# A change to a kernel

A Trainium2 kernel in raw Bass. Each change is traced through the code before it is run; then its result is given, and at the end why.

## The inputs

From the reference program:

~~~python
kernel_name = 'mk_perceiver_d2_seqx_r8_ce5e40'
~~~

The reference program's inputs, by name, type and shape:

~~~text
x: float32 [8, 64, 256]
ctx_2048: float32 [8, 128, 256]
L0_xattn_Wq: float32 [256, 256]
L0_xattn_bq: float32 [256]
L0_xattn_Wkv: float32 [256, 512]
L0_xattn_bkv: float32 [512]
L0_xattn_Wp: float32 [256, 256]
L0_xattn_bp: float32 [256]
L0_attn_Wq: float32 [256, 2048]
L0_attn_Wk: float32 [256, 2048]
L0_attn_Wv: float32 [256, 2048]
L0_attn_Wo: float32 [2048, 256]
L0_attn_lambda_init: float32 [16]
L0_ffn_w_gate: float32 [256, 8]
L0_ffn_w_gate_up: float32 [8, 256, 256]
L0_ffn_w_down: float32 [8, 128, 256]
L0_ffn_w_sh_gate_up: float32 [256, 1024]
L0_ffn_w_sh_down: float32 [512, 256]
L1_xattn_q_w: float32 [256, 2048]
L1_xattn_q_b: float32 [2048]
L1_xattn_k_w: float32 [256, 2048]
L1_xattn_k_b: float32 [2048]
L1_xattn_v_w: float32 [256, 2048]
L1_xattn_v_b: float32 [2048]
L1_xattn_ki_w: float32 [256, 2048]
L1_xattn_ki_b: float32 [2048]
L1_xattn_vi_w: float32 [256, 2048]
L1_xattn_vi_b: float32 [2048]
L1_xattn_o_w: float32 [2048, 256]
L1_xattn_o_b: float32 [256]
L1_xattn_nq_s: float32 [2048]
L1_xattn_nkt_s: float32 [2048]
L1_xattn_nki_s: float32 [2048]
L1_attn_W_latent: float32 [256, 128]
L1_attn_b_latent: float32 [128]
L1_attn_W_d: float32 [256, 2048]
L1_attn_b_d: float32 [2048]
L1_attn_W_proj: float32 [2048, 256]
L1_attn_b_proj: float32 [256]
L1_ffn_Wg: float32 [8, 256]
L1_ffn_w1: float32 [8, 704, 256]
L1_ffn_w3: float32 [8, 704, 256]
L1_ffn_w2: float32 [8, 256, 704]
~~~

## The kernel

This version passes the check below. Parts that the changes do not touch are left out, as marked.

~~~python
from contextlib import ExitStack
import numpy as np
import concourse.bass as bass
from concourse import mybir
ALU = mybir.AluOpType
ACT = mybir.ActivationFunctionType
AX = mybir.AxisListType
F32 = mybir.dt.float32
F32R = mybir.dt.float32r
BF16 = mybir.dt.bfloat16
I16 = mybir.dt.int16
P = 128
D = 256
C2 = D // P
B, T = 8, 64
NT = B * T // P
NTOK = B * T
S = 128
NKT = B
H = 16
HD0 = 16
HW = 64
HD = 128
# ... lines 24 to 32 left out
VG = 4
# ... lines 34 to 36 left out
L1A = (60, 8, 512, 512)
L1F = (68, 44, 512, 256)
QB, KB, VB, NQ, NK, DB = 0, 16, 32, 48, 64, 80
LB, XVB = 96, 97
NVEC = 99
# ... lines 42 to 45 left out
class Count:
    def __init__(self, base):
        self.base, self.n = base, 0
    def up(self):
        self.n += 1
        return self.base + self.n
def build(nc, x_in, ctx_in, w_x0, w_l0a, w_l0f, w_l1p, w_l1x, w_l1a, w_l1f, gates, vecs, rows, ident_in, mask_in, rope_in, rotm_in, wl_in, out):
    with ExitStack() as top:
        def sem(name):
            return top.enter_context(nc.semaphore(name))
        def sb(name, shape, dt=F32, ctx=top):
            return ctx.enter_context(nc.sbuf_tensor(name, shape, dt))
        ps = top.enter_context(nc.psum_tensor("ps", [P, 8, 512], F32))
        x = sb("x", [P, NT, D])
        xn = sb("xn", [P, NT, D])
        xt_hi = sb("xt_hi", [P, C2, NTOK], F32R)
# ... lines 62 to 71 left out
        vec = sb("vec", [P, NVEC])
# ... lines 73 to 79 left out
        raw = sb("raw", [P, 2, 1024])
# ... lines 81 to 86 left out
        st, pr = soft[:, 0, :], soft[:, 1:3, :]
# ... lines 88 to 99 left out
        wl = sb("wl", [P, C2, HD])
        wl_hi = sb("wl_hi", [P, C2, HD], F32R)
        wl_lo = sb("wl_lo", [P, C2, HD], F32R)
# ... lines 103 to 107 left out
        a_loaded = [sem("a_loaded_0"), sem("a_loaded_1")]
        b_loaded = [sem("b_loaded_0"), sem("b_loaded_1")]
        a_hi, b_hi = sem("a_hi"), sem("b_hi")
        a_split, b_split = sem("a_split"), sem("b_split")
        a_used, b_used = sem("a_used"), sem("b_used")
        ln_step, ln_pow, ln_xn, ln_t, ln_hi, ln_lo = (sem(n) for n in ("ln_step", "ln_pow", "ln_xn", "ln_t", "ln_hi", "ln_lo"))
        x0 = {n: sem("x0_" + n) for n in (
            "wx_hi", "kb", "kbe", "wk_lo", "mm", "qe", "ke", "ve", "dve", "q1", "q2", "vr", "qrep", "kint", "kd", "k1", "kres", "k2", "krep", "idbf", "vti", "vi_t", "vi",
# ... lines 116 to 118 left out
        l0 = {n: sem("l0_" + n) for n in ("lam", "q", "v", "qe", "ke", "ve", "s", "se", "dve", "sh", "e", "d", "t", "te", "pv", "ohi", "olo")}
        ff = {n: sem("ff_" + n) for n in ("lg", "dve", "shift", "e", "comb", "ghi", "glo", "g", "sg", "h", "hhi", "hlo", "ev")}
        l1 = {n: sem("l1_" + n) for n in ("set", "sqq", "kst", "qst", "sqk", "acck", "accq", "accp", "ms", "var", "diag", "placed", "s", "se", "dve", "sh", "e", "p", "t", "te", "u", "uhi", "ulo", "ohi", "olo")}
        la = {n: sem("la_" + n) for n in ("whi", "wlo", "lt", "lte", "late", "rot", "dve", "kr", "krot", "q", "qe", "s", "se", "sh", "e", "p", "t", "te", "pv", "ohi", "olo")}
        x_ready = sem("x_ready")
        y_done = sem("y_done")
        stored = sem("stored")
        def mm3(o, a, b, start, stop, **kw):
            nc.tensor.matmul(o, a[0], b[0], start=start, stop=False, **kw)
            nc.tensor.matmul(o, a[0], b[1], start=False, stop=False, **kw)
            return nc.tensor.matmul(o, a[1], b[0], start=False, stop=stop, **kw)
        def xt(c, lo, n):
            return xt_hi[:, c, lo:lo + n], xt_lo[:, c, lo:lo + n]
        def wa(u, lo, n):
            return wa_hi[:, u, lo:lo + n], wa_lo[:, u, lo:lo + n]
# ... lines 134 to 139 stand in the diff
            u, a, cols = k % 2, stage[2], stage[2] + stage[3]
            old = not isinstance(n, int) or n >= 2
            if old:
                sp.wait_ge(a_split, n - 1)
                if first:
                    sp.wait_ge(b_split, n - 1)
            block_of = src[bass.ds(m, 1)].rearrange("a p m -> p (a m)")
            sp.dma_start(raw[:, u, 0:a], block_of[:, 0:a]).then_inc(a_loaded[u], 16)
            if old:
                sp.wait_ge(b_split, n - 1)
            sp.dma_start(raw[:, u, a:cols], block_of[:, a + skip:cols + skip]).then_inc(b_loaded[u], 16)
        def load_first(sp, src, stage, skip=0):
            for u in range(2):
                load_block(sp, stage[0] + u, u, u, src, stage, skip, stage is L1A)
        def load_rest(sp, src, stage):
            first, count = stage[0], stage[1]
# ... lines 156 to 161 stand in the diff
            heads = w_l0a[VG * g:VG * (g + 1), :, 4 * P:6 * P].rearrange("a p (c d) -> c p a d", c=C2)
            for c in range(C2):
                sp.dma_start(wv_raw[:, c, :].rearrange("p (a d) -> p a d", a=VG), heads[c]).then_inc(wv_loaded, 16)
        def load_heads(sp):
            a, cols = L0A[2], L0A[2] + L0A[3]
            load_values(sp, 1)
            for n in range(2, H + 2):
                if n < H:
                    sp.wait_ge(a_split, n - 1)
                    sp.dma_start(raw[:, n % 2, 0:a], w_l0a[n, :, 0:a]).then_inc(a_loaded[n % 2], 16)
                if n > 3:
                    sp.wait_ge(b_split, n - 3)
                    sp.dma_start(raw[:, n % 2, a:cols], w_l0a[n - 2, :, a + 2 * P:cols + 2 * P]).then_inc(b_loaded[n % 2], 16)
                if n % VG == 0 and n // VG + 1 < H // VG:
                    load_values(sp, n // VG + 1)
        def load_projections(sp):
            for j in range(2 * H):
                n, w, off = L1P[0] + j // 2, L1P[2], 0 if j >= H else L1P[2]
                split, loaded_ = (a_split, a_loaded) if j % 2 == 0 else (b_split, b_loaded)
                sp.wait_ge(split, n - 1)
                sp.dma_start(raw[:, n % 2, w * (j % 2):w * (j % 2 + 1)], w_l1p[j % H, :, off:off + w]).then_inc(loaded_[n % 2], 16)
        def hi_part(act, part, i, k, stage, stride=2):
            n, u = stride * i + k, k % 2
            old = not isinstance(n, int) or n >= 2
            cols = slice(0, stage[2]) if part == "a" else slice(stage[2], stage[2] + stage[3])
            dst, loaded_, done, used = (wa_hi, a_loaded, a_hi, a_used) if part == "a" else (wb_hi, b_loaded, b_hi, b_used)
            act.wait_ge(loaded_[u], 16 * ((stride // 2) * i + k // 2) + 16)
            if old:
                act.wait_ge(used, n - 1)
            nc.scalar.activation(dst[:, u, 0:cols.stop - cols.start], raw[:, u, cols], ACT.Copy).then_inc(done, 1)
        def lo_part(pool, part, i, k, stage, stride=2):
            n, u = stride * i + k, k % 2
            cols = slice(0, stage[2]) if part == "a" else slice(stage[2], stage[2] + stage[3])
            hi, lo, ready, done = (wa_hi, wa_lo, a_hi, a_split) if part == "a" else (wb_hi, wb_lo, b_hi, b_split)
            w = cols.stop - cols.start
            pool.wait_ge(ready, n + 1)
            nc.gpsimd.tensor_tensor(lo[:, u, 0:w], raw[:, u, cols], hi[:, u, 0:w].bitcast(F32), ALU.subtract).then_inc(done, 1)
        def next_part(f, eng, i, u, stage, following, lead=1):
            n = 2 * i + u + lead if isinstance(i, int) else 0
            if n < stage[1] or (n == stage[1] and following):
                f(eng, "a", i, stage[0] + u + lead, following if n == stage[1] else stage)
        def peeled(eng, count, step):
            for u in range(2):
                step(0, u)
            with eng.Fori(1, count // 2 - 1) as i:
                for u in range(2):
                    step(i, u)
            for u in range(2):
                step(count // 2 - 1, u)
        def lo_parts(pool, stage, following, lead=1):
            def step(i, u):
                lo_part(pool, "b", i, stage[0] + u, stage)
                next_part(lo_part, pool, i, u, stage, following, lead)
            peeled(pool, stage[1], step)
# ... lines 216 to 218 left out
        def ln_dve_stats(dve, n, k):
            c = Count(LNS * (2 * n + k))
# ... lines 221 to 228 left out
            nc.vector.tensor_scalar(vareps[:, 2 * k:2 * k + 2], mv[:, 2 * k:2 * k + 2, 1], 1e-5, None, ALU.add).then_inc(ln_step, 1)
        def ln_dve_norm(dve, n):
            for k in range(2):
                dve.wait_ge(ln_pow, 2 * n + k + 1)
                for t in half(k):
                    last = nc.vector.tensor_scalar(xn[:, t, :], x[:, t, :], mv[:, t, 0:1], rstd[:, t:t + 1], ALU.subtract, ALU.mult)
# ... lines 235 to 239 left out
        def ln_dve_split(dve, n):
            for j in range(2):
                bank, hi, lo = ln_views(j)
                dve.wait_ge(ln_hi, 2 * n + j + 1)
                nc.vector.tensor_tensor(lo, bank, hi.bitcast(F32), ALU.subtract).then_inc(ln_lo, 1)
# ... lines 245 to 260 left out
        def ln_act(act, n):
            for j in range(2):
                bank, hi, _ = ln_views(j)
                act.wait_ge(ln_t, 2 * n + j + 1)
                nc.scalar.activation(hi, bank, ACT.Copy).then_inc(ln_hi, 1)
        def twice(off):
            return row[:, off:off + D].unsqueeze(1).broadcast_to([1, 2, D])
        def y_start(off):
            src = twice(off) if off is not None else zero[:, :].broadcast_to([1, 512])
# ... lines 270 to 280 left out
        def close_y(dve, n, whole):
            for k in range(2):
                dve.wait_ge(*((y_done, n + 1) if k == 0 else whole))
                v = x[:, 2 * k:2 * k + 2, :].rearrange("p t d -> p (t d)")
                nc.vector.tensor_tensor(v, ps[:, 6 + k, :], v, ALU.add).then_inc(x_ready, 1)
# ... lines 286 to 351 left out
        qc = sb("qc", [P, B, 2, T], ctx=m4)
        qsn = sb("qsn", [P, B, 2, T], ctx=m4)
        lt = sb("lt", [P, NTOK], ctx=m4)
        lat = sb("lat", [P, NT, HD], ctx=m4)
        krot = sb("krot", [P, 2, NTOK], ctx=m4)
# ... lines 357 to 366 left out
        def setup_sync(sp):
# ... lines 368 to 374 left out
            for dst, src in ((vec, vecs), (mask, mask_in), (rope, rope_in), (gate, gates), (rotm, rotm_in), (wl, wl_in)):
                sp.dma_start(dst[:], src).then_inc(consts, 16)
        CONSTS = 6 * 16
        def clear_idle(eng, buf, signal):
            heads = buf[:, :, 0:H * HW].rearrange("p t (h w) -> p t h w", w=HW)
            eng.memset(heads[:, :, :, 3 * HD0:HW], 0.0).then_inc(signal, 1)
# ... lines 381 to 390 left out
        def l0x_pe_before(pe):
# ... lines 392 to 420 left out
            pe.wait_ge(ln_lo, 2)
# ... lines 422 to 433 left out
            pe.wait_ge(x0["qe"], 1)
# ... lines 435 to 447 left out
        def l0x_turn(pe, pair, part):
            if part:
                pe.wait_ge(x0["qkt"], 2 * pair + part)
# ... lines 451 to 458 left out
        def exists(i, n):
            return not isinstance(i, int) or n >= 0
# ... lines 461 to 501 left out
        def l0x_pool(pool):
# ... lines 503 to 508 left out
            nc.gpsimd.tensor_tensor(qv, qv, qr[:].unsqueeze(2).broadcast_to([P, NT * H, HD0]), ALU.mult).then_inc(x0["q2"], 1)
            pool.wait_ge(x0["vr"], 1)
            nc.gpsimd.tensor_tensor(flat(vti[:]), flat(vf[:]), rnd[:, :].broadcast_to([P, C2 * B * S]), ALU.subtract).then_inc(x0["vti"], 1)
        def l0x_pool_units(pool):
# ... lines 513 to 518 left out
            def bias(n):
# ... lines 520 to 523 left out
                nc.gpsimd.tensor_scalar(nb[:, b:b + 1], nm[:, b:b + 1], qs[:, col:col + 1], LN255, ALU.mult, ALU.add).then_inc(x0["nb"], 1)
# ... lines 525 to 539 left out
        def l0x_act(act):
# ... lines 541 to 552 left out
            def values(c):
                act.wait_ge(x0["mm"], (3, 5)[c])
                nc.scalar.activation(vf[:, c, :], flat(ps[:, VBANK[c][0]:VBANK[c][1], :]), ACT.Identity, bias=vec[:, XVB + c:XVB + c + 1]).then_inc(x0["ve"], 1)
            def key_part(r, j, src):
                dst = k_rep[:, 4 * j:4 * j + 4, 0:H * HW].rearrange("p t (h w) -> p t h w", w=HW)[:, :, :, r * HD0:(r + 1) * HD0]
                nc.scalar.activation(dst, src[:, 4 * j:4 * j + 4, :].rearrange("p t (h e) -> p t h e", e=HD0), ACT.Copy).then_inc(x0["k1"] if r == 0 else x0["k2"], 1)
# ... lines 559 to 561 left out
            nc.scalar.activation(flat(qf[:]), flat(ps[:, 0:2, :]), ACT.Copy, scale=0.25).then_inc(x0["qe"], 1)
# ... lines 563 to 569 left out
            def unit(n):
# ... lines 571 to 577 left out
                nc.scalar.activation(ei[:, n % RING, :], slot(n), ACT.Exp, bias=nb[:, n % 3:n % 3 + 1],
                                     scale=qs[:, col:col + 1], accum_out=sums[:, u, k:k + 1]).then_inc(x0["e"], 1)
# ... lines 580 to 583 left out
            for c in range(C2):
                act.wait_ge(x0["at_t"], c + 1)
                nc.scalar.activation(xt_hi[:, c, :], ps[:, 2 + c, :], ACT.Copy, scale=vs[:, c:c + 1]).then_inc(x0["at_hi"], 1)
            act.wait_ge(l0["lam"], 1)
            nc.scalar.activation(lam[:], ps[:, 1, 0:H], ACT.Exp, scale=-1.0).then_inc(l0["lam"], 1)
        def l0x_dve(dve):
            c = Count(0)
            step = x0["dve"]
# ... lines 592 to 605 left out
            def amax(src, s):
                nc.vector.tensor_reduce(s, src, AX.X, ALU.max, apply_absolute_value=True).then_inc(step, 1)
                c.up()
            def scale_of(s, r, sem_done):
                dve.wait_ge(step, c.base + c.n)
                nc.vector.tensor_scalar(s, s, 1.0 / 127.0, 1e-8, ALU.mult, ALU.max).then_inc(step, 1)
                dve.wait_ge(step, c.up())
                nc.vector.reciprocal(r, s).then_inc(sem_done, 1)
                if sem_done is step:
                    dve.wait_ge(step, c.up())
            def heads(ap, j):
# ... lines 617 to 619 left out
            for j in range(2):
                dve.wait_ge(x0["mm"], j + 1)
                dve.wait_ge(x0["kbe"], 1)
                nc.vector.tensor_tensor(kf[:, 4 * j:4 * j + 4, :], ps[:, 2 + 2 * j:4 + 2 * j, :].rearrange("p b (t d) -> p (b t) d", d=D),
                                        kb[:].unsqueeze(1).broadcast_to([P, 4, D]), ALU.add).then_inc(x0["ke"], 1)
# ... lines 625 to 629 left out
            for j in range(2):
                nc.vector.tensor_tensor(heads(kf, j), heads(kf, j), per_head(kr, j), ALU.mult).then_inc(step, 1)
                c.up()
            for j in range(2):
                dve.wait_ge(step, c.n - 1 + j)
                kj = kf[:, 4 * j:4 * j + 4, :].rearrange("p t d -> p (t d)")
                nc.vector.tensor_scalar(kj, kj, ROUND, ROUND, ALU.add, ALU.subtract).then_inc(x0["kint"], 1)
            for j in range(2):
                dve.wait_ge(x0["kint"], j + 1)
                nc.vector.tensor_tensor(heads(kf, j), heads(kf, j), per_head(ks, j), ALU.mult).then_inc(x0["kd"], 1)
            qv = qf[:].rearrange("p t (h e) -> p (t h) e", e=HD0)
            dve.wait_ge(x0["qe"], 1)
# ... lines 642 to 667 left out
            def turned(pair, part):
                cols = slice(PART * P * part, min(PART * P * (part + 1), NTOK + B * S))
                dve.wait_ge(x0["turn"], 2 * pair + part + 1)
                nc.vector.tensor_copy(qkt[:, pair % 2, cols], bank_bf(1)[:, 0:cols.stop - cols.start]).then_inc(x0["qkt"], 1)
# ... lines 672 to 697 left out
            for k in range(C2):
                dve.wait_ge(x0["at_hi"], k + 1)
                nc.vector.scalar_tensor_tensor(xt_lo[:, k, :], ps[:, 2 + k, :], vs[:, k:k + 1], xt_hi[:, k, :].bitcast(F32), ALU.mult, ALU.subtract).then_inc(x0["at_lo"], 1)
            lc = Count(0)
            dve.wait_ge(l0["lam"], 2)
            nc.vector.tensor_scalar(lam[:], lam[:], 1.0, None, ALU.add).then_inc(l0["dve"], 1)
# ... lines 704 to 706 left out
            nc.vector.tensor_scalar(lam[:], lam[:], -1.0, None, ALU.mult).then_inc(l0["dve"], 1)
# ... lines 708 to 727 left out
        def l0a_project(pe, h, u):
            pe.wait_ge(a_split, h + N1 + 1)
            for k, name in enumerate(("q", "k")):
# ... lines 731 to 734 left out
                last.then_inc(l0[name] if k == 0 else a_used, 1)
# ... lines 736 to 743 left out
        def l0a_pv(pe, h, u):
            pe.wait_ge(l0["te"], h + 1)
            pe.wait_ge(l0["ve"], VG * (h // VG + 1))
            if exists(h, h - 1):
                pe.wait_ge(l0["olo"], h)
# ... lines 749 to 754 left out
        def l0a_scores(pe, h, u):
            pe.wait_ge(l0["qe"], h + 1)
# ... lines 757 to 764 left out
        def l0a_out(pe, h, u, first=False, final=False):
            pe.wait_ge(l0["olo"], h + 1)
            pe.wait_ge(b_split, h + N1 + 1)
# ... lines 768 to 783 left out
        def l0a_pe(pe):
# ... lines 785 to 787 left out
            pe.wait_ge(ln_lo, 4)
# ... lines 789 to 818 left out
        def l0a_act(act):
# ... lines 820 to 824 left out
            def turned(h):
                act.wait_ge(l0["t"], h + 1)
                nc.scalar.activation(flat(ddt[:]), ps[:, 3, 0:2 * P], ACT.Copy).then_inc(l0["te"], 1)
            def after(h, u):
                act.wait_ge(l0["pv"], h + 1)
                if h >= 2:
                    act.wait_ge(b_used, h + N1 - 1)
                nc.scalar.activation(by_batch(ot_hi[:, u, 0, :]), banks45(), ACT.Copy).then_inc(l0["ohi"], 1)
            for h in range(H):
# ... lines 834 to 837 left out
                nc.scalar.activation(qh[:], ps[:, 0, :], ACT.Copy).then_inc(l0["qe"], 1)
                act.wait_ge(a_used, N1 + h + 1)
# ... lines 840 to 847 left out
                nc.scalar.activation(pr[:, u, :], st, ACT.Exp, scale=T ** -0.5).then_inc(l0["e"], 1)
# ... lines 849 to 863 left out
        def l0a_dve(dve):
# ... lines 865 to 870 left out
            def after(h, u):
                dve.wait_ge(l0["ohi"], h + 1)
                nc.vector.tensor_tensor(by_batch(ot_lo[:, u, 0, :]), banks45(), by_batch(ot_hi[:, u, 0, :]).bitcast(F32), ALU.subtract).then_inc(l0["olo"], 1)
# ... lines 874 to 878 left out
            def head(h, u):
# ... lines 880 to 884 left out
                nc.vector.tensor_tensor(st.rearrange("p (f g k) -> p f g k", f=2, g=4), ps[:, 0:2, 0:256].rearrange("p f (g k) -> p f g k", g=4),
                                        mask[:].unsqueeze(1).unsqueeze(1).broadcast_to([P, 2, 4, T]), ALU.add).then_inc(l0["se"], 1)
                dve.wait_ge(l0["se"], h + 1)
                nc.vector.tensor_reduce(mx[:], groups(st), AX.X, ALU.max).then_inc(l0["dve"], 1)
                dve.wait_ge(l0["dve"], c.up())
                nc.vector.tensor_tensor(groups(st), groups(st), wide(mx[:], 8, T), ALU.subtract).then_inc(l0["sh"], 1)
# ... lines 891 to 895 left out
                nc.vector.tensor_reduce(sm[:], groups(pr[:, u, :]), AX.X, ALU.add).then_inc(l0["dve"], 1)
# ... lines 897 to 899 left out
                nc.vector.tensor_scalar(rc[:, 4:8], rc[:, 4:8], lam[:, bass.ds(h, 1)], None, ALU.mult).then_inc(l0["dve"], 1)
                dve.wait_ge(l0["dve"], c.up())
                nc.vector.tensor_tensor(groups(pr[:, u, :]), groups(pr[:, u, :]), wide(rc[:], 8, T), ALU.mult).then_inc(l0["dve"], 1)
                dve.wait_ge(l0["dve"], c.up())
                assert c.n == STEPS0
                nc.vector.tensor_tensor(dd[:, u, :], pr[:, u, 0:256], pr[:, u, 256:512], ALU.add).then_inc(l0["d"], 1)
# ... lines 906 to 921 left out
        def route_dve(dve, k):
            c = Count(RSTEPS * k)
            step = ff["dve"]
            dve.wait_ge(ff["lg"], k + 1)
            nc.vector.memset(lg[:, :, 8:16], SENT)
            nc.vector.tensor_copy(lg[:, :, 0:8], ps[:, 6, 0:8 * NT].rearrange("p (t e) -> p t e", t=NT)).then_inc(step, 1)
            dve.wait_ge(step, c.up())
            for t in range(NT):
                last = nc.vector.max(top8[:, t, :], lg[:, t, :])
            last.then_inc(step, 1)
            dve.wait_ge(step, c.up())
            nc.vector.tensor_tensor(ssum[:], top8[:, :, 0], top8[:, :, 1], ALU.add).then_inc(step, 1)
            dve.wait_ge(step, c.up())
            nc.vector.scalar_tensor_tensor(sh[:], wide(ssum[:], NT, 8), -0.5, lg[:, :, 0:8], ALU.mult, ALU.add).then_inc(ff["shift"], 1)
            nc.vector.memset(top8[:, :, 2:8], SENT).then_inc(step, 1)
            dve.wait_ge(step, c.up())
            for t in range(NT):
                last = nc.vector.match_replace(rep[:, t, :], top8[:, t, :], lg[:, t, :], -SENT)
            last.then_inc(step, 1)
            dve.wait_ge(step, c.up())
            nc.vector.tensor_tensor(sel[:], rep[:, :, 0:8], lg[:, :, 0:8], ALU.not_equal).then_inc(step, 1)
            dve.wait_ge(step, c.up())
            assert c.n == RSTEPS
            dve.wait_ge(ff["e"], k + 1)
            nc.vector.tensor_scalar(sh[:], sh[:], 1.0, 0.5, ALU.add, ALU.mult).then_inc(ff["comb"], 1)
            dve.wait_ge(ff["comb"], 2 * k + 1)
            nc.vector.tensor_tensor(comb[:, 0:8, :].rearrange("p e t -> p t e"), sel[:], sh[:], ALU.mult).then_inc(ff["comb"], 1)
        def ffn_up(pe, n, m, u):
            pe.wait_ge(a_split, n + 1)
            if exists(m, m - 2):
                pe.wait_ge(ff["h"], m - 1)
            for k in range(2):
                for c in range(C2):
                    last = mm3(ps[:, 2 * u + k, :], wa(u, 2 * P * k + c * P, P), (xt_hi[:, c, :], xt_lo[:, c, :]), c == 0, c == 1)
                last.then_inc(ff["g"] if k == 0 else a_used, 1)
# ... lines 957 to 974 left out
        def ffn_dve(dve, n, m, u, old):
            dve.wait_ge(ff["sg"], m + 1)
            dve.wait_ge(a_used, n + 1)
            if exists(m, m - 2):
                dve.wait_ge(ff["hlo"], m - 1)
            nc.vector.tensor_tensor(hh[:, u, :], sg[:, u, :], ps[:, 2 * u + 1, :], ALU.mult).then_inc(ff["h"], 1)
# ... lines 981 to 995 left out
        def l0f_pe(pe):
            ln_pe(pe, 2)
            pe.wait_ge(ff["glo"], 1)
            pe.wait_ge(ln_lo, 6)
            def down(m, u):
                pe.wait_ge(ff["hlo"], m + 1)
                pe.wait_ge(b_split, m + N2 + 1)
                if exists(m, m - 2):
                    pe.wait_ge(ff["ev"], m - 1)
                ffn_down(m, u, 4 + 2 * u, 0, P, True, True, m is CH0 - 1).then_inc(b_used, 1)
# ... lines 1006 to 1104 left out
        def query_squares(act, m):
# ... lines 1106 to 1111 left out
            nc.scalar.activation(query_square(m), ps[:, QBANKS[m % 3], :], ACT.Square, bias=vec[:, QB + m:QB + m + 1]).then_inc(l1["sqq"], 1)
        def key_store(dve, m):
            bank = 2 + 2 * (m % 2)
            dve.wait_ge(used_of(m), block_of(m) + 1)
            nc.vector.tensor_scalar(row_of(kst, m), flat(ps[:, bank:bank + 2, :]), vec[:, KB + m:KB + m + 1], None, ALU.add).then_inc(l1["kst"], 1)
        def key_acc(dve, m):
# ... lines 1118 to 1120 left out
            else:
                nc.vector.tensor_tensor(acc[:, 0:1024], acc[:, 0:1024], sq[:, 0:1024], ALU.add).then_inc(l1["acck"], 1)
            dve.wait_ge(l1["acck"], m + 1)
        def query_store(dve, m):
            dve.wait_ge(l1["sqq"], m + 1)
            nc.vector.tensor_scalar(row_of(qst, m), ps[:, QBANKS[m % 3], :], vec[:, QB + m:QB + m + 1], nqk[:, m:m + 1], ALU.add, ALU.mult).then_inc(l1["qst"], 1)
# ... lines 1127 to 1161 left out
        def values_x(pe, h, u):
            pe.wait_ge(l1["ulo"], 2 * (h // 2) + 2)
            pe.wait_ge(a_split, h + NX + 1)
            if h >= 2:
                pe.wait_ge(l1["olo"], h - 1)
            for c in range(C2):
                last = mm3(ps[:, VALUE_BANK[u], :], wa(u, c * P, P), (u_hi[:, c, u, :], u_lo[:, c, u, :]), c == 0, c == 1)
            last.then_inc(a_used, 1)
        def out_x(pe, h, u):
            pe.wait_ge(l1["olo"], h + 1)
            pe.wait_ge(b_split, h + NX + 1)
            y_add(lambda t: (ot_hi[:, u, 0, t * P:(t + 1) * P], ot_lo[:, u, 0, t * P:(t + 1) * P]), wb(u, 0, D), False, h is H - 1).then_inc(b_used, 1)
# ... lines 1174 to 1179 left out
        def l1x_pe(pe):
# ... lines 1181 to 1186 left out
            pe.wait_ge(ln_lo, 8)
# ... lines 1188 to 1234 left out
        def l1x_pool(pool):
            ln_pool(pool, 3)
            nc.gpsimd.tensor_tensor(nqk[:], vec[:, NQ:NQ + H], vec[:, NK:NK + H], ALU.mult).then_inc(l1["set"], 1)
# ... lines 1238 to 1256 left out
        def l1x_act(act):
# ... lines 1258 to 1274 left out
            def turned(h, u):
                act.wait_ge(l1["t"], h + 1)
                if h >= 4:
                    act.wait_ge(l1["u"], 2 * (h // 2) - 2)
                nc.scalar.activation(ptx[:, h // 2 % 2, :, :, u * T:(u + 1) * T], ps[:, u, :].rearrange("p (g q t) -> p g q t", g=4, t=T), ACT.Copy).then_inc(l1["te"], 1)
            def mixed(pair, c):
                act.wait_ge(l1["u"], 2 * pair + c + 1)
                if pair:
                    act.wait_ge(a_used, NX + 2 * pair)
                nc.scalar.activation(by_pair(u_hi, c), mixed_in_bank(), ACT.Copy).then_inc(l1["uhi"], 1)
            def outs(h, u):
                act.wait_ge(a_used, h + NX + 1)
                if exists(h, h - 2):
                    act.wait_ge(b_used, h + NX - 1)
                nc.scalar.activation(ot_hi[:, u, 0, :], ps[:, VALUE_BANK[u], :], ACT.Identity, bias=vec[:, bass.ds(h + VB, 1)]).then_inc(l1["ohi"], 1)
# ... lines 1290 to 1292 left out
            def pair_step(n):
                some(exps, 2 * n + 4, 0)
                some(outs, 2 * n, 0)
                split_a(hi_part, act, 2 * n + 2)
                if within(2 * n + 2):
                    mixed(n + 1, 0)
                some(outs, 2 * n + 1, 1)
                some(exps, 2 * n + 5, 1)
                some(turned, 2 * n + 4, 0)
                split_a(hi_part, act, 2 * n + 3)
                split_b(hi_part, act, 2 * n + 2)
                if within(2 * n + 2):
                    mixed(n + 1, 1)
                some(turned, 2 * n + 5, 1)
                split_b(hi_part, act, 2 * n + 3)
# ... lines 1308 to 1310 left out
        def l1x_dve(dve):
# ... lines 1312 to 1320 left out
            def variance(cols, mean, n):
                dve.wait_ge(l1["ms"], n)
                nc.vector.tensor_scalar(rms[:, cols], mean, 1.0 / (H * HD), 1e-6, ALU.mult, ALU.add).then_inc(l1["var"], 1)
            for m in range(H):
# ... lines 1325 to 1331 left out
                if m == MS_AT + 3:
                    dve.wait_ge(l1["var"], 2)
                    nc.vector.tensor_tensor(acc[:, 0:1024].rearrange("p (t n) -> p t n", n=P), ident[:].unsqueeze(1).broadcast_to([P, NKT, P]),
                                            rms[:, 0:NKT].unsqueeze(2).broadcast_to([P, NKT, P]), ALU.mult).then_inc(l1["diag"], 1)
# ... lines 1336 to 1344 left out
            nc.vector.tensor_tensor(rk, rk, rms[:, NKT:NKT + NT].unsqueeze(2).broadcast_to([P, NT, S]), ALU.mult).then_inc(l1["placed"], 1)
            dve.wait_ge(l1["placed"], 2)
            def scores(m, u):
                c = Count(STEPS1 * m)
                dve.wait_ge(l1["s"], m + 1)
                nc.vector.tensor_tensor(st, ps[:, u, :], rk.rearrange("p g k -> p (g k)"), ALU.mult).then_inc(l1["se"], 1)
                dve.wait_ge(l1["se"], m + 1)
                nc.vector.tensor_reduce(mx[:, 4 * u:4 * u + 4], groups(st, 4), AX.X, ALU.max, negate=True).then_inc(l1["dve"], 1)
                dve.wait_ge(l1["dve"], c.up())
                nc.vector.tensor_scalar(mx[:, 4 * u:4 * u + 4], mx[:, 4 * u:4 * u + 4], HD ** -0.5, None, ALU.mult).then_inc(l1["sh"], 1)
            def weights(m, u):
                c = Count(STEPS1 * m + 1)
                dve.wait_ge(l1["e"], m + 1)
                nc.vector.reciprocal(rc[:, 0:4], sm[:, 4 * u:4 * u + 4]).then_inc(l1["dve"], 1)
                dve.wait_ge(l1["dve"], c.up())
                nc.vector.tensor_tensor(groups(pr[:, u, :], 4), groups(pr[:, u, :], 4), wide(rc[:, 0:4], 4, S), ALU.mult).then_inc(l1["p"], 1)
# ... lines 1361 to 1363 left out
            def outs(h, u):
                dve.wait_ge(l1["ohi"], h + 1)
                nc.vector.scalar_tensor_tensor(ot_lo[:, u, 0, :], ps[:, VALUE_BANK[u], :], vec[:, bass.ds(h + VB, 1)], ot_hi[:, u, 0, :].bitcast(F32), ALU.add, ALU.subtract).then_inc(l1["olo"], 1)
            def some(f, h, *rest):
                if within(h):
                    f(h, *rest)
            def pair_step(n):
                some(weights, 2 * n + 4, 0)
                some(outs, 2 * n, 0)
                some(scores, 2 * n + 5, 1)
                if within(2 * n + 2):
                    mixed(n + 1, 0)
                some(weights, 2 * n + 5, 1)
                some(outs, 2 * n + 1, 1)
                if within(2 * n + 2):
                    mixed(n + 1, 1)
                some(scores, 2 * n + 6, 0)
# ... lines 1381 to 1391 stand in the diff
                last.then_inc(la["q"] if a == 0 else a_used, 1)
        def l1a_scores(pe, j):
            pe.wait_ge(la["qe"], j + 1)
            if exists(j, j - 1):
                pe.wait_ge(la["se"], j)
            apart(pe)
            for b in range(B):
                cols = slice(b * T, (b + 1) * T)
                nc.tensor.matmul(ps[:, 3, cols], qc[:, b, :, :].rearrange("p a k -> p (a k)"), krot[:, 0, cols], start=True, stop=False)
                last = nc.tensor.matmul(ps[:, 3, cols], qsn[:, b, :, :].rearrange("p a k -> p (a k)"), krot[:, 1, cols], start=False, stop=True)
            last.then_inc(la["s"], 1)
        def l1a_turn(pe, j, u):
            pe.wait_ge(la["p"], j + 1)
            if exists(j, j - 1):
                pe.wait_ge(la["te"], j)
            for k in range(NT):
                last = nc.tensor.transpose(ps[:, 2, k * P:(k + 1) * P], pr[:, u, k * P:(k + 1) * P], ident[:])
            last.then_inc(la["t"], 1)
        def l1a_pv(pe, j, u):
            pe.wait_ge(la["te"], j + 1)
            if exists(j, j - 1):
                pe.wait_ge(la["olo"], j)
            apart(pe)
            for b in range(B):
                k0 = T * (b % 2)
                last = nc.tensor.matmul(ps[:, 4 + b % 2, (b // 2) * P:(b // 2 + 1) * P], lat[k0:k0 + T, b // 2, :], dtl[k0:k0 + T, b // 2, :], start=True, stop=True)
            last.then_inc(la["pv"], 1)
        def l1a_out_of(u, a, t):
            return ot_hi[:, u, a, t * P:(t + 1) * P], ot_lo[:, u, a, t * P:(t + 1) * P]
        def l1a_out(pe, j, u, a):
            if a == 0:
                pe.wait_ge(la["olo"], j + 1)
                pe.wait_ge(b_split, j + NA + 1)
# ... lines 1425 to 1472 stand in the diff
            last.then_inc(b_used, 1)
# ... lines 1474 to 1480 stand in the diff
            ln_act(act, 4)
            act.wait_ge(la["lt"], 1)
# ... lines 1483 to 1510 stand in the diff
            rc_, rs_ = (rope[:, k, :].unsqueeze(1).broadcast_to([P, B, T]) for k in range(2))
            def by(ap):
# ... lines 1513 to 1564 stand in the diff
            mid = CH1 // 2
            if m == mid:
                return [(0, 0, HALF, False, True), (1, HALF, P, True, False)]
            return [(0, 0, P, m == 0, False)] if m < mid else [(1, 0, P, False, m == CH1 - 1)]
        CHUNKS = 4 * CH1
        def l1f_pe(pe):
            ln_pe(pe, 5)
            pe.wait_ge(ln_lo, 12)
            def down(k):
                m, pair = CH0 + k, k // CH1
                pe.wait_ge(ff["hlo"], m + 1)
                pe.wait_ge(b_split, NF + k + 1)
                for e, r0, r1, first, final in experts_of(k % CH1):
                    if first:
# ... lines 1579 to 1581 left out
            for k in range(CHUNKS):
                ffn_up(pe, NF + k, CH0 + k, k % 2)
# ... lines 1584 to 1590 left out
        def l1f_pool(pool):
            ln_pool(pool, 5)
            lo_part(pool, "a", 0, NF + 1, L1F)
            for k in range(CHUNKS):
                lo_part(pool, "b", 0, NF + k, L1F)
                if k + 2 < CHUNKS:
                    lo_part(pool, "a", 0, NF + k + 2, L1F)
        def l1f_act(act):
            hi_part(act, "a", 0, NF + 1, L1F)
            load_table(act, ACT.Silu)
            ln_act(act, 5)
            for k in range(CHUNKS):
                m = CH0 + k
                ffn_act(act, m, k % 2)
                hi_part(act, "b", 0, NF + k, L1F)
                if k + 2 < CHUNKS:
                    hi_part(act, "a", 0, NF + k + 2, L1F)
                if k == 1:
                    route_act(act, 1)
                ffn_act_hi(act, m, k % 2, NF + k - 1)
        def l1f_dve(dve):
            ln_dve(dve, 5)
            for k in range(CHUNKS):
                ffn_dve(dve, NF + k, CH0 + k, k % 2, None)
# ... lines 1615 to 1617 left out
                if (k - 1) % CH1 == CH1 // 2 or (k and k % CH1 == 0):
                    e = 2 * (k // CH1) if k % CH1 else 2 * (k // CH1) - 1
                    ffn_add(dve, 4 + 2 * (e % 2), e, NF + k, e + CH0)
            ffn_add(dve, 6, E1 - 1, NF + CHUNKS, E1 - 1 + CH0)
        block = top.enter_context(nc.Block())
        @block.sync
        def _(sp):
            setup_sync(sp)
            for src, stage in zip((w_l0a, w_l0f, w_l1p, w_l1x, w_l1a, w_l1f)[:6], (L0A, L0F, L1P, L1X, L1A, L1F)):
                if stage is L0A:
                    load_first(sp, src, stage, 2 * P)
                    sp.wait_ge(x0["qrep"], 1)
                    sp.wait_ge(x0["krep"], 2)
                    load_values(sp, 0)
                    l0x_sync(sp)
# ... lines 1633 to 1640 stand in the diff
            sp.wait_ge(stored, 16)
        @block.gpsimd
        def _(pool):
            setup_pool(pool)
            ln_pool(pool, 0)
            l0x_pool(pool)
            l0x_pool_units(pool)
            l0a_pool(pool)
            l0f_pool(pool)
            l1x_pool(pool)
            l1a_pool(pool)
            l1f_pool(pool)
        @block.scalar
        def _(act):
# ... lines 1655 to 1676 left out
def kernel(**inputs):
# ... lines 1678 to 1692 left out
    w_l0a = cat([by_head(g["L0_attn_Wq"], HD), by_head(g["L0_attn_Wk"], HD), by_head(g["L0_attn_Wv"], HD), head_rows(g["L0_attn_Wo"], H)], axis=2)
# ... lines 1694 to 1696 left out
    w_l1p = cat([by_head(g["L1_xattn_q_w"], HD), by_head(g["L1_xattn_ki_w"], HD)], axis=2)
    w_l1x = cat([by_head(g["L1_xattn_vi_w"], HD), head_rows(g["L1_xattn_o_w"], H)], axis=2)
    wd = g["L1_attn_W_d"].reshape(C2, P, H // 2, 2, HD).transpose(2, 1, 3, 0, 4).reshape(H // 2, P, 512)
    wpr = g["L1_attn_W_proj"].reshape(H // 2, 2, P, D).transpose(0, 2, 1, 3).reshape(H // 2, P, 512)
    w_l1a = cat([wd, wpr], axis=2)
# ... lines 1702 to 1704 left out
    w_l1f = cat([turned_rows(g["L1_ffn_w1"]), turned_rows(g["L1_ffn_w3"]), g["L1_ffn_w2"].transpose(0, 2, 1).reshape(n1, P, D)], axis=2)
# ... lines 1706 to 1713 left out
    half = HD // 2
# ... lines 1715 to 1720 left out
    named = {
        "x_in": g["x"].reshape(NT, P, D).transpose(1, 0, 2), "ctx_in": g["ctx_2048"].transpose(1, 0, 2), "w_x0": w_x0, "w_l0a": w_l0a, "w_l0f": w_l0f,
        "w_l1p": w_l1p, "w_l1x": w_l1x, "w_l1a": w_l1a, "w_l1f": w_l1f, "gates": gates, "vecs": vecs, "rows": rows,
# ... lines 1724 to 1734 left out
~~~

## The check

Each version is built for the chip and then run in the instruction-level simulator with its race detector on. The run must end, and the outputs must be finite and agree with the reference within bounds. A version can fail by a data race, a semaphore race, a deadlock, NaN or inf, wrong values, a read of memory that it has not written, or a refusal by the build. The simulator fills memory that was never written with NaN and refuses most reads of bytes that still belong to an earlier tile. The race detector takes semaphore waits and drains, with what follows from them, as order. Queue order serves between TensorE's matmuls and transposes, except in the row-tile case below; on another engine it does not order a compute instruction's write after an earlier compute instruction's read, whatever the distance. It also counts as data races, when nothing orders them, two engines on one PSUM bank and 32-partition quadrant, reads included; two matmuls from different row tiles of one tiling mode into one bank and quadrant; and two Pool instructions in which different Q7 cores both read or both write the same 16 partitions, the cores being counted from each operand's start partition. A wait on an engine's compute instruction covers its earlier compute instructions. Most reads of SBUF or PSUM bytes last written under another tensor's name are refused, padding included.

## Change 1, to the kernel above

~~~diff
--- before.py
+++ after.py
@@ -134,6 +134,7 @@
         def wb(u, lo, n, k0=0, k1=P):
             return wb_hi[k0:k1, u, lo:lo + n], wb_lo[k0:k1, u, lo:lo + n]
         SET_UP = 6
+        NA, NF = L1A[0], L1F[0]
         def apart(eng):
             eng.sem_inc(passed_pool if eng is nc.gpsimd else passed_pe, 1)
         def load_block(sp, n, k, m, src, stage, skip=0, first=False):
@@ -156,6 +157,23 @@
             with sp.Fori(1, count // 2) as i:
                 for u in range(2):
                     load_block(sp, 2 * i + (first + u), u, 2 * i + u, src, stage)
+        def load_part(sp, part, j):
+            n, src, stage = NA + j, w_l1a, L1A
+            m = j
+            if j >= L1A[1]:
+                src, stage, m = w_l1f, L1F, j - L1A[1]
+            lo, hi = (0, stage[2]) if part == "a" else (stage[2], stage[2] + stage[3])
+            split, loaded_ = (a_split, a_loaded) if part == "a" else (b_split, b_loaded)
+            sp.wait_ge(split, n - 1)
+            sp.dma_start(raw[:, n % 2, lo:hi], src[m, :, lo:hi]).then_inc(loaded_[n % 2], 16)
+        def load_latent(sp):
+            load_part(sp, "a", 2)
+            load_part(sp, "a", 3)
+            for j in range(L1A[1] + 2):
+                if 1 <= j and j + 1 < L1A[1] + 2:
+                    load_part(sp, "b", j + 1)
+                if j + 4 < L1A[1] + 2:
+                    load_part(sp, "a", j + 4)
         def load_values(sp, g):
             if g:
                 sp.wait_ge(wv_lo, g)
@@ -1381,11 +1399,11 @@
             for n in range(-3, H // 2):
                 pair_step(n)
             close_y(dve, 3, (b_used, NX + H))
-        NA, NF = L1A[0], L1F[0]
-        def l1a_project(pe, j, u):
+        STEPS = L1A[1]
+        def l1a_project(pe, j, u, heads=(0, 1)):
             pe.wait_ge(a_split, j + NA + 1)
-            for a in range(2):
-                if exists(j, j - 1):
+            for a in heads:
+                if j:
                     pe.wait_ge(la["qe"], j)
                 for c in range(C2):
                     last = mm3(ps[:, a, :], wa(u, 2 * P * a + c * P, P), (xt_hi[:, c, :], xt_lo[:, c, :]), c == 0, c == 1)
@@ -1425,48 +1443,41 @@
             last = y_add(lambda t: l1a_out_of(u, a, t), wb(u, a * D, D))
             if a == 1:
                 last.then_inc(b_used, 1)
-        def l1a_step(pe, j, u):
-            if exists(j, j - 1):
-                l1a_project(pe, j, u)
-            if exists(j, j - 2):
-                l1a_out(pe, j - 2, u, 0)
-            if exists(j, j - 1):
-                l1a_turn(pe, j - 1, 1 - u)
-            if exists(j, j - 2):
-                l1a_out(pe, j - 2, u, 1)
-            if exists(j, j - 1):
-                l1a_pv(pe, j - 1, 1 - u)
-            l1a_scores(pe, j)
         def l1a_pe(pe):
             pe.wait_ge(x_ready, 8)
             y_start(R_PB)
             ln_pe(pe, 4)
-            pe.wait_ge(ln_lo, 10)
+            pe.wait_ge(ln_lo, 8)
             pe.wait_ge(la["wlo"], 1)
             for c in range(C2):
                 last = mm3(ps[:, 2, :], (wl_hi[:, c, :], wl_lo[:, c, :]), (xt_hi[:, c, :], xt_lo[:, c, :]), c == 0, c == 1)
             last.then_inc(la["lt"], 1)
-            l1a_project(pe, 0, 0)
+            l1a_project(pe, 0, 0, (0,))
             pe.wait_ge(la["lte"], 1)
             nc.tensor.matmul(ps[:, 3, :], rotm[:], lt[:], start=True, stop=True).then_inc(la["rot"], 1)
             for t in range(NT):
                 last = nc.tensor.transpose(ps[:, 4, t * HD:(t + 1) * HD], lt[:, t * P:(t + 1) * P], ident[:])
             last.then_inc(la["lt"], 1)
+            l1a_project(pe, 0, 0, (1,))
             pe.wait_ge(la["kr"], 1)
             nc.tensor.matmul(ps[:, 5, :], rotm[:], krot[:, 0, :], start=True, stop=True).then_inc(la["rot"], 1)
             pe.wait_ge(la["late"], 1)
             pe.wait_ge(la["krot"], 1)
-            for u in range(2):
-                l1a_step(pe, u, u)
-            with pe.Fori(1, H // 4) as i:
-                for u in range(2):
-                    l1a_step(pe, 2 * i + u, u)
-            l1a_out(pe, H // 2 - 2, 0, 0)
-            l1a_turn(pe, H // 2 - 1, 1)
-            l1a_out(pe, H // 2 - 2, 0, 1)
-            l1a_pv(pe, H // 2 - 1, 1)
-            pe.wait_ge(la["olo"], H // 2)
-            pe.wait_ge(b_split, H // 2 + NA)
+            for j in range(STEPS):
+                l1a_scores(pe, j)
+                if j + 1 < STEPS:
+                    l1a_project(pe, j + 1, (j + 1) % 2)
+                if j >= 1:
+                    l1a_pv(pe, j - 1, (j - 1) % 2)
+                if j >= 2:
+                    for a in range(2):
+                        l1a_out(pe, j - 2, j % 2, a)
+                l1a_turn(pe, j, j % 2)
+            l1a_out(pe, STEPS - 2, 0, 0)
+            l1a_pv(pe, STEPS - 1, 1)
+            l1a_out(pe, STEPS - 2, 0, 1)
+            pe.wait_ge(la["olo"], STEPS)
+            pe.wait_ge(b_split, STEPS + NA)
             for t in range(NT):
                 for a in range(2):
                     last = y_tile(t, l1a_out_of(1, a, t), wb(1, a * D, D), False, a == 1)
@@ -1474,7 +1485,11 @@
         def l1a_pool(pool):
             ln_pool(pool, 4)
             lo_part(pool, "a", 0, NA + 1, L1A)
-            lo_parts(pool, L1A, L1F, 2)
+            for j in range(STEPS + 1):
+                if j:
+                    lo_part(pool, "b", 0, NA + j - 1, L1A)
+                if j + 2 <= STEPS:
+                    lo_part(pool, "a", 0, NA + j + 2, L1A if j + 2 < STEPS else L1F)
         def banks45f(a):
             return ps[:, 4:6, :].rearrange("p e (b a k) -> p a e b k", a=2, k=T)[:, a]
         def l1a_act(act):
@@ -1483,28 +1498,29 @@
             nc.scalar.activation(lt[:], ps[:, 2, :], ACT.Identity, bias=vec[:, LB:LB + 1]).then_inc(la["lte"], 1)
             act.wait_ge(la["lt"], 2)
             nc.scalar.activation(lat[:].rearrange("p t d -> p (t d)"), ps[:, 4, :], ACT.Copy).then_inc(la["late"], 1)
-            def after(j, u):
+            def turned(j):
                 act.wait_ge(la["t"], j + 1)
                 nc.scalar.activation(flat(dtl[:]), ps[:, 2, :], ACT.Copy).then_inc(la["te"], 1)
+            def outs(j, u):
                 act.wait_ge(la["pv"], j + 1)
-                if exists(j, j - 2):
+                if j >= 2:
                     act.wait_ge(b_used, j + NA - 1)
                 for a in range(2):
                     last = nc.scalar.activation(by_batch(ot_hi[:, u, a, :]), banks45f(a), ACT.Copy)
                 last.then_inc(la["ohi"], 1)
-            def step(i, u):
-                j = 2 * i + u
-                if exists(j, j - 1):
-                    hi_part(act, "b", i, NA + u - 1, L1A)
-                next_part(hi_part, act, i, u, L1A, None)
-                if exists(j, j - 1):
-                    after(j - 1, 1 - u)
+            hi_part(act, "a", 0, NA + 1, L1A)
+            for j in range(STEPS):
                 act.wait_ge(la["sh"], j + 1)
-                nc.scalar.activation(pr[:, u, :], st, ACT.Exp, scale=HD ** -0.5).then_inc(la["e"], 1)
-            peeled(act, H // 2, step)
-            hi_part(act, "a", 0, NF, L1F)
-            hi_part(act, "b", 0, NA + H // 2 - 1, L1A)
-            after(H // 2 - 1, 1)
+                nc.scalar.activation(pr[:, j % 2, :], st, ACT.Exp, scale=HD ** -0.5).then_inc(la["e"], 1)
+                if j:
+                    hi_part(act, "b", 0, NA + j - 1, L1A)
+                if j + 2 <= STEPS:
+                    hi_part(act, "a", 0, NA + j + 2, L1A if j + 2 < STEPS else L1F)
+                if j:
+                    outs(j - 1, (j - 1) % 2)
+                turned(j)
+            hi_part(act, "b", 0, NA + STEPS - 1, L1A)
+            outs(STEPS - 1, 1)
         STEPSA = 3
         def l1a_dve(dve):
             ln_dve(dve, 4)
@@ -1513,52 +1529,55 @@
                 return ap.rearrange("p (b k) -> p b k", k=T)
             dve.wait_ge(la["lte"], 1)
             nc.vector.tensor_tensor(by(lcos[:]), by(lt[:]), rc_, ALU.mult).then_inc(la["dve"], 1)
+            def queries(j, a):
+                dve.wait_ge(la["q"] if a == 0 else a_used, j + 1 if a == 0 else j + NA + 1)
+                bias = vec[:, DB + 2 * j + a:DB + 2 * j + a + 1]
+                nc.vector.scalar_tensor_tensor(qc[:, :, a, :], by(ps[:, a, :]), bias, rc_, ALU.add, ALU.mult)
+                last = nc.vector.scalar_tensor_tensor(qsn[:, :, a, :], by(ps[:, a, :]), bias, rs_, ALU.add, ALU.mult)
+                if a == 1:
+                    last.then_inc(la["qe"], 1)
+            queries(0, 0)
             dve.wait_ge(la["rot"], 1)
             nc.vector.tensor_tensor(by(lsin[:]), by(ps[:, 3, :]), rs_, ALU.mult).then_inc(la["dve"], 1)
             dve.wait_ge(la["dve"], 2)
             nc.vector.tensor_tensor(krot[:, 0, :], lcos[:], lsin[:], ALU.subtract).then_inc(la["kr"], 1)
-            def queries(j):
-                if exists(j, j - 1):
-                    dve.wait_ge(la["s"], j)
-                for a in range(2):
-                    dve.wait_ge(la["q"] if a == 0 else a_used, j + 1 if a == 0 else j + NA + 1)
-                    bias = vec[:, bass.ds(2 * j + (DB + a), 1)]
-                    nc.vector.scalar_tensor_tensor(qc[:, :, a, :], by(ps[:, a, :]), bias, rc_, ALU.add, ALU.mult)
-                    last = nc.vector.scalar_tensor_tensor(qsn[:, :, a, :], by(ps[:, a, :]), bias, rs_, ALU.add, ALU.mult)
-                last.then_inc(la["qe"], 1)
-            def after(j, u):
+            def outs(j, u):
                 dve.wait_ge(la["ohi"], j + 1)
                 for a in range(2):
                     last = nc.vector.tensor_tensor(by_batch(ot_lo[:, u, a, :]), banks45f(a),
                                                    by_batch(ot_hi[:, u, a, :]).bitcast(F32), ALU.subtract)
                 last.then_inc(la["olo"], 1)
-            def step(j, u):
+            def shifted(j):
                 c = Count(2 + STEPSA * j)
-                queries(j)
-                if not exists(j, j - 1):
-                    dve.wait_ge(la["rot"], 2)
-                    nc.vector.tensor_copy(krot[:, 1, :], ps[:, 5, :]).then_inc(la["krot"], 1)
-                if exists(j, j - 1):
-                    after(j - 1, 1 - u)
                 dve.wait_ge(la["s"], j + 1)
                 nc.vector.tensor_tensor(groups(st), groups(ps[:, 3, :]), mask[:].unsqueeze(1).broadcast_to([P, 8, T]), ALU.add).then_inc(la["se"], 1)
                 dve.wait_ge(la["se"], j + 1)
                 nc.vector.tensor_reduce(mx[:], groups(st), AX.X, ALU.max).then_inc(la["dve"], 1)
                 dve.wait_ge(la["dve"], c.up())
                 nc.vector.tensor_tensor(groups(st), groups(st), wide(mx[:], 8, T), ALU.subtract).then_inc(la["sh"], 1)
+            def weights(j, u):
+                c = Count(3 + STEPSA * j)
                 dve.wait_ge(la["e"], j + 1)
                 nc.vector.tensor_reduce(sm[:], groups(pr[:, u, :]), AX.X, ALU.add).then_inc(la["dve"], 1)
                 dve.wait_ge(la["dve"], c.up())
                 nc.vector.reciprocal(rc[:], sm[:]).then_inc(la["dve"], 1)
                 dve.wait_ge(la["dve"], c.up())
-                assert c.n == STEPSA
                 nc.vector.tensor_tensor(groups(pr[:, u, :]), groups(pr[:, u, :]), wide(rc[:], 8, T), ALU.mult).then_inc(la["p"], 1)
-            for u in range(2):
-                step(u, u)
-            with dve.Fori(1, H // 4) as i:
-                for u in range(2):
-                    step(2 * i + u, u)
-            after(H // 2 - 1, 1)
+            queries(0, 1)
+            dve.wait_ge(la["rot"], 2)
+            nc.vector.tensor_copy(krot[:, 1, :], ps[:, 5, :]).then_inc(la["krot"], 1)
+            for j in range(STEPS):
+                shifted(j)
+                if j + 1 < STEPS:
+                    queries(j + 1, 0)
+                elif j:
+                    outs(j - 1, (j - 1) % 2)
+                weights(j, j % 2)
+                if j + 1 < STEPS:
+                    queries(j + 1, 1)
+                    if j:
+                        outs(j - 1, (j - 1) % 2)
+            outs(STEPS - 1, 1)
             close_y(dve, 4, (b_used, NA + H // 2))
         HALF = 64
         def experts_of(m):
@@ -1633,8 +1652,12 @@
                     load_heads(sp)
                 elif stage is L1P:
                     load_projections(sp)
+                elif stage is L1A:
+                    load_first(sp, src, stage)
+                    load_latent(sp)
                 else:
-                    load_first(sp, src, stage)
+                    if stage is not L1F:
+                        load_first(sp, src, stage)
                     load_rest(sp, src, stage)
             sp.wait_ge(ff["ev"], CH0 - 1 + E1)
             sp.dma_start(out, x[:]).then_inc(stored, 16)
~~~

### Trace

1. Hunks in order.
- `NA, NF` move up to sit beside `SET_UP`.
- `load_part` and `load_latent` are new. They touch `raw`, `a_loaded`, `b_loaded`, `a_split` and `b_split`, for L1A blocks 2 to 7 and the first two L1F blocks.
- `l1a_project` takes `heads` and loses `exists`. It touches banks 0 and 1, `la["q"]` and `a_used`.
- `l1a_step` goes. `l1a_pe` changes `pe.wait_ge(ln_lo, 10)` to 8, splits projection 0 by head, and unrolls eight steps in a new order (banks 0 to 5, the y banks).
- `l1a_pool` becomes an explicit loop.
- `l1a_act` splits `after` into `turned` and `outs` (`dtl`, `ot_hi`, `pr`).
- `l1a_dve` is split into `queries`, `outs`, `shifted` and `weights`.
- The sync block uses `load_latent` and skips `load_first` for L1F.

2. Loads. `load_first` brings n=60 and 61. `load_latent` brings "a" for j=2, 3, then 4 to 9, and "b" for j=2 to 9. Blocks j=8 and 9 are n=68 and 69, m=0 and 1 of `w_l1f`, with b columns 512:768. `load_rest` then begins at n=70. Every block is loaded once. Is the order live? Pool does a61, a62, b60, a63, b61, a64. Sync's a64 waits `a_split` 63 (a62 is split), b62 waits `b_split` 61 (b60), and a65 waits 64 (a63). Each needs only an earlier Pool step, and each `raw` half is reused only after its split, which itself waited for the hi part. At the end Pool does b67 at j=8, and a68 comes at j=6. Neither side sticks.

3. Act's hi parts. `hi_part` with i=0 and k=n waits `16*(n//2)+16` on slot n%2, the usual count. a62 waits `a_used` 61, given by `l1a_project(pe, 0, 0, (1,))`. a63 waits 62, given by project(1), which PE issues right after scores(0). b62 at j=3 waits `b_used` 61, given by out(0) in PE's trip j=2. All of these can be met.

4. The start of `l1a_pe`. The lines are `ln_pe(pe, 4)`, `pe.wait_ge(ln_lo, 8)`, `pe.wait_ge(la["wlo"], 1)`, then a `mm3` into bank 2 that reads `xt_hi[:, c, :], xt_lo[:, c, :]`. Who writes `xt_lo`? `ln_dve_split(dve, n)` loops j over 0 and 1, waits `ln_hi` for 2n+j+1, subtracts into `lo` and increments `ln_lo` each time. The count is thus 2(n+1) after layer norm n. The other consumers agree: 2 for n=0, 4 for n=1, 6 for n=2, 8 for n=3 in `l1x_pe`, and 12 for n=5 in `l1f_pe`. For n=4 the values are 9 and 10. The threshold 8 was already awaited in `l1x_pe`, so it orders nothing new.

5. Does another wait cover it? `ln_pe(pe, 4)` hands transposes to Act, which waits `ln_t` and writes hi. DVE then waits `ln_hi` and writes lo. Both follow PE's transposes. The body of `ln_pe` is left out, but each printed caller needs its own `ln_lo` wait afterwards. `la["wlo"]` concerns the split of `wl`, a constant; its increment is not in the printed lines. Nothing printed in `l1a_pool` gives it, and no printed line makes it depend on DVE's n=4 split. For j=0 `l1a_project` waits only `a_split`, which comes after the lt product anyway. Pool's a61 split comes after `ln_pool(pool, 4)` and Act's hi part of block 61, and `l1a_act` waits no `ln_lo`, so it does not imply the lo write either.

6. The consequence. After issuing the n=4 transposes, PE finds `ln_lo` at 8 and goes on to the lt matmul. Its reads of `xt_hi` are unordered against `nc.scalar.activation(hi, bank, ACT.Copy)`, and its reads of `xt_lo` against the DVE subtract. The Trainium skill's architecture page says engines run in parallel and synchronise only through semaphores. PE needs only to retire four token tiles of transposes, while Act and DVE need a cross-engine round trip for each half, so the overlap is real as well as unordered. The values read could be those of the previous layer norm: finite, initialised and under the same tensor names, so no unwritten-memory refusal comes first.

7. PE loop against DVE. At j=0, scores(0) waits `qe` 1, given by queries(0,1). shifted(0) waits `s` 1, and queries(1,0) waits `q` 2, given by project(1), which itself waits `qe` 1. weights(0) waits `e` 1 and gives `p` 1, and turn(0) takes it. At j=1, pv(0) waits `te` 1. Act's outs(0) waits `pv` 1, DVE's outs(0) comes after queries(2,1), and project(2) precedes pv(0) on PE. No cycle. At j=7, DVE runs shifted, outs(6), weights. Act does exp 7 before outs(6), and pv(6) precedes turn(7). It closes.

8. Reuse of buffers. Does queries(j+1,0) overwrite `qc` under scores(j)? shifted(j) has waited `s` j+1, so no. Does `turned(j+1)` overwrite `dtl` under pv(j)? Its wait on turn(j+1) covers pv(j), issued earlier on PE. `pr[j%2]` at exp j was last read by turn(j-2), whose `t` Act has waited in turned(j-2). `ot_hi` slots wait `b_used` j+NA-1, the count after out(j-2). `st` is rewritten only after `e` is waited.

9. Step counts. `la["dve"]` is 2 after setup. shifted(j) waits 3+3j; weights, with base 3+3j, waits 4+3j and 5+3j. These match three increments a step. Bank 4 is protected for pv(0) by `late`, bank 5 by `krot`, and bank 3 by `se` for j≥1; for scores(0) the `lsin` read precedes `kr`. The early projections sit in banks 0 and 1.

10. Weighing. The reordered pipeline holds where the lines show it. The lowered `ln_lo` threshold does not: it leaves the lt product, and possibly projection 0, unordered after the n=4 split writes. Wrong values might follow, but the race detector should meet the `xt_hi`/`xt_lo` conflict first, at the opening of the latent stage. The forecast is a data race.

Verdict before the run: it fails with a data race (chance of passing: 3 in 100).

### Result

The version failed with a data race.

~~~text
RaceCondition: Single-core race (core 0)
READ(xt_hi) without proper synchronization with prior op WRITE(xt_hi) which is Activation instruction #467, but this READ is only synchronized with Activation instructions through #466.
Prior Instruction I-2623 : ACT Activation wait:S[ln_t]>=9 out=[dt.float32r@xt_hi_set:[[1024, 128], [128, 2], [512, 2], [1, 128]]] in=[dt.float32@ps_set:[[4096, 128], [1, 512]], 0, 1, 0] func=ActivationFunctionType.Copy  update:S[ln_hi]++1
Current Instruction I-8764 :  PE Matmult wait:S[la_wlo]>=1 out=[dt.float32@ps_set+1024:[[4096, 128], [1, 512]]] in=[dt.float32r@xt_hi_set:[[1024, 128], [1, 512]], dt.float32r@wl_hi_set:[[256, 128], [1, 128]]] start_tensor_calc=True stop_tensor_calc=False tile_size=(128, 128) tile_position=(0, 0) 
~~~

## Trying a fix

Steps 4 to 6 found this fault. The message's WRITE(xt_hi), Activation #467 with `ln_t` at 9, is the first hi copy of layer norm 4; the READ, I-8764, is the opening lt matmul. The repair has to supply `ln_lo` 10, the count after both halves of n=4.

~~~diff
--- before.py
+++ after.py
@@ -1448,5 +1448,5 @@
             y_start(R_PB)
             ln_pe(pe, 4)
-            pe.wait_ge(ln_lo, 8)
+            pe.wait_ge(ln_lo, 10)
             pe.wait_ge(la["wlo"], 1)
             for c in range(C2):
~~~

With `ln_lo` at 10, both lo subtracts of layer norm 4 are done, and each waited for its `ln_hi`, so the lt product and projection 0 follow every write of `xt_hi` and `xt_lo`. DVE issues these subtracts before it waits for `lte`, so no deadlock is added. The remaining risk is a second fault in the reordered loops or the new load order that the first race hid; the trace's counts for them close. Chance of passing: 88 in 100.

The patched version passed the check.

The pass confirms that awaiting 10 closes the race and that the build and the simulator's checks find nothing else in the reloaded, reordered stage; the patched version was not run on a chip. The patch cures the fault. It takes back one line of the change, giving up only an overlap that was never safe. The forecast's claim that DVE subtracts before it waits for `lte` rests on the left-out body of `ln_dve`. The printed `ln_lo` waits elsewhere need no mending.

## Why change 1 failed

The rule that decides the case is that a wait on a running count orders only the increments up to its threshold, and a wait whose threshold the same engine has already awaited in an earlier stage adds no order. It comes from the message and from the Trainium skill's architecture page, on which semaphores alone synchronise the engines. Before the change `pe.wait_ge(ln_lo, 10)` protected these reads. On a chip PE could read the previous norm's halves, so the hazard is real there (not run).

The trace in hindsight. The forecast was right, and steps 4 to 6 decided it. Step 5 rested on left-out lines, the bodies of `ln_pe` and `ln_pool` and the increment of `la["wlo"]`; the message settles that none of them orders the Act write before this read. Step 6's claim of real overlap is reasoning about timing, not run.

The patched version, which differs only in the threshold, supports steps 2, 3 and 7 to 9 on the reordered loads and loops, as far as the simulator checks them. No second fault showed.

To carry over. When a wait on a counter shared by successive stages is changed, recompute the cumulative count for this stage, and check whether an earlier stage had already brought the semaphore to the new threshold.
